# A change to a kernel

A Trainium2 kernel in Tile for eight cores. Each change is traced through the code before it is run; then its result is given, and at the end why.

## The inputs

From the reference program:

~~~python
kernel_name = 'mk_adj_resnorm_d2_adj_r2_9432c3'
~~~

The reference program's inputs, by name, type and shape, before any split over the cores:

~~~text
x: bfloat16 [5120, 64]
adj: bfloat16 [5120, 5120]
L0_gnn_W_u: bfloat16 [64, 64]
L0_gnn_diag_u: bfloat16 [2048]
L0_gnn_par_u: bfloat16 [2]
L0_gnn_W_i: bfloat16 [64, 64]
L0_gnn_diag_i: bfloat16 [3072]
L0_gnn_par_i: bfloat16 [2]
L0_gnn_ln_gamma: bfloat16 [64]
L0_gnn_ln_beta: bfloat16 [64]
L1_gnn_W: bfloat16 [64, 64]
L1_gnn_b: bfloat16 [64]
~~~

## The kernel

This version passes the check below.

~~~python
from concourse import bass, mybir
BF = mybir.dt.bfloat16
F32 = mybir.dt.float32
ALU = mybir.AluOpType
ACTF = mybir.ActivationFunctionType
ENG = mybir.EngineType
AX = mybir.AxisListType
SHARD = ("core_a", "core_b", "hbm")
GROUPS = [list(range(8))]
EPS = 1e-5
TINY = 1e-12
G1 = 384
def input_shard_spec():
    return {"x": (SHARD, None), "adj": (None, SHARD)}
def kernel(tc, ins, outs):
    nc = tc.nc
    V, S, T, P, Y = nc.vector, nc.scalar, nc.tensor, nc.gpsimd, nc.sync
    out = outs[0]
    adj = ins["adj"]
    with (
        tc.sbuf_pool(name="big", bufs=1) as big,
        tc.sbuf_pool(name="work", bufs=1) as wk,
        tc.psum_pool(name="ps", bufs=1) as ps,
    ):
        A = big.tile([128, 40, 640], BF, name="A")
        AT = big.tile([128, 5, 40, 128], BF, name="AT")
        eall = big.tile([128, 8, 5 * 65], BF, name="eall")
        recv = [big.tile([128, 8, 64], BF, name=f"recv{a}") for a in range(5)]
        zall = [big.tile([128, 8, 64], BF, name=f"zall{a}") for a in range(5)]
        gath = [big.tile([32, 8, 256], BF, name=f"gath{i}") for i in range(5)]
        def bank(n, shape, dt, name):
            return ps.tile(shape, dt, name=name, tag=f"b{n}")
        xb = wk.tile([128, 5, 64], BF, name="xb")
        d40 = wk.tile([40, 128], BF, name="d40")
        wui = wk.tile([64, 2, 64], BF, name="wui")
        par = wk.tile([128, 4], BF, name="par")
        gd = wk.tile([128, 2, 128], BF, name="gd")
        bb = wk.tile([128, 64], BF, name="bb")
        w1 = wk.tile([128, 128], BF, name="w1")
        xt = wk.tile([128, 3, 128], BF, name="xt")
        def load(g, lo, hi, a0=0, a1=5):
            r0 = 640 * g
            Y.dma_start(out=A[:, 5 * g + a0 : 5 * g + a1, lo:hi],
                        in_=adj[r0 + 128 * a0 : r0 + 128 * a1, lo:hi].rearrange("(a p) c -> p a c", p=128))
        manual = tc.manual_schedule(engines={ENG.PE, ENG.DVE, ENG.Activation, ENG.SP, ENG.Pool})
        manual.__enter__()
        vpid = nc.vector.partition_id()
        P.dma_start(out=d40[0:16, :], in_=ins["L0_gnn_diag_u"][:].rearrange("(r p) -> r p", p=128))
        P.dma_start(out=d40[16:40, :], in_=ins["L0_gnn_diag_i"][:].rearrange("(r p) -> r p", p=128))
        P.dma_start(out=par[:, 0:2], in_=ins["L0_gnn_par_u"][:].partition_broadcast(128))
        idx = wk.tile([128, 136], BF, name="idx")
        P.memset(idx[:], 1.0)
        P.affine_select(idx[:], idx[:], pattern=[[1, 136]], base=-8, channel_multiplier=-1,
                        compare_op=ALU.is_equal, fill=0.0)
        ident = idx[:, 8:136]
        Y.dma_start(out=xb[:], in_=ins["x"][:, :].rearrange("(a p) f -> p a f", p=128))
        load(0, 0, G1)
        Y.dma_start(out=par[:, 2:4], in_=ins["L0_gnn_par_i"][:].partition_broadcast(128))
        Y.dma_start(out=wui[:, 0, :], in_=ins["L0_gnn_W_u"][:, :])
        Y.dma_start(out=wui[:, 1, :], in_=ins["L0_gnn_W_i"][:, :])
        for g in range(1, 4):
            load(g, 0, G1)
        for i, n in enumerate(("L0_gnn_ln_gamma", "L0_gnn_ln_beta")):
            Y.dma_start(out=gd[:, i, 0:64], in_=ins[n][:].partition_broadcast(128))
        for r in range(2):
            Y.dma_start(out=w1[64 * r : 64 * r + 64, 64 * r : 64 * r + 64], in_=ins["L1_gnn_W"][:, :])
        Y.dma_start(out=bb[:], in_=ins["L1_gnn_b"][:].partition_broadcast(128))
        S.preload_act_table(ACTF.Sqrt)
        coll = tc.collective(
            replica_groups=GROUPS,
            shared_outs=[eall[:], *[r[:] for r in recv], *[z[:] for z in zall], *[g[:] for g in gath]],
            sems=16,
        )
        cc = coll.__enter__()
        sem_e, sem_g, sem_h, sem_z = cc.sems[0], cc.sems[1:6], cc.sems[6:11], cc.sems[11:16]
        junk = wk.tile([128, 512], BF, name="junk")
        V.memset(junk[:], 0.0)
        idd = wk.tile([40, 2, 40], BF, name="idd")
        V.memset(idd[:], 0.0)
        V.tensor_copy(idd[0:16, 0, :], ident[0:16, 0:40])
        V.tensor_tensor(idd[:, 1, :], ident[0:40, 0:40], idd[:, 0, :], ALU.subtract)
        V.memset(w1[0:64, 64:128], 0.0)
        V.memset(w1[64:128, 0:64], 0.0)
        epsc = wk.tile([128, 1], F32, name="epsc")
        P.memset(epsc[:], EPS)
        cb = wk.tile([128, 128], BF, name="cb")
        P.memset(cb[:], 0.0)
        P.memset(cb[0:64, 0:64], -1.0 / 64)
        P.memset(cb[64:128, 64:128], -1.0 / 64)
        P.tensor_tensor(cb[:], cb[:], ident, ALU.add)
        def warm(n, b=7):
            if n == 0:
                return
            pj = bank(b, [128, 512], F32, "pj")
            for _ in range(n):
                T.matmul(pj[:], lhsT=junk[:, 0:128], rhs=junk[:], start=True, stop=True, skip_group_check=True)
        C1, C2 = [0, 1, 2], [3, 4]
        def transposes(cs, k, b0, b1, defer=False, parts=((0, 5),)):
            n = len(cs)
            tp = [bank(b, [128, n, 5, 64], BF, "tp") for b in (b0, b1)]
            for a in range(5):
                for ci, c in enumerate(cs):
                    for r in range(2):
                        h = slice(64 * r, 64 * r + 64)
                        T.transpose(tp[r][:, ci, a, :], A[h, 5 * k + a, 128 * c : 128 * c + 128],
                                    ident[h, h], tile_position=(64 * r, 0))
            def evac():
                for r, copy in enumerate((V.tensor_copy, S.copy)):
                    for lo, hi in parts:
                        copy(AT[:, cs[0] : cs[-1] + 1, 5 * k + lo : 5 * k + hi, 64 * r : 64 * r + 64], tp[r][:, :, lo:hi, :])
            if defer:
                return evac
            evac()
        warm(3)
        pxx = bank(2, [64, 5, 128], BF, "pxx")
        for a in range(5):
            T.transpose(pxx[:, a, :], xb[:, a, :], ident)
        xt5 = wk.tile([64, 5, 128], BF, name="xt5")
        S.copy(xt5[:], pxx[:])
        warm(1)
        pd = bank(0, [128, 2, 40], F32, "pd")
        T.matmul(pd[:], lhsT=d40[:], rhs=idd[:], start=True, stop=True)
        warm(2)
        eown = wk.tile([128, 5, 65], BF, name="eown")
        V.memset(eown[:, :, 64:65], 1.0)
        xm = wk.tile([128, 5], F32, name="xm")
        V.tensor_reduce(xm[:], xb[:], AX.X, ALU.add)
        V.tensor_scalar(xm[:], xm[:], 1.0 / 64, None, ALU.mult)
        xc = wk.tile([128, 5, 64], F32, name="xc")
        V.tensor_tensor(xc[:], xb[:], xm[:].unsqueeze(2).to_broadcast([128, 5, 64]), ALU.subtract)
        wsum = wk.tile([64, 2], F32, name="wsum")
        V.tensor_reduce(wsum[:], wui[:], AX.X, ALU.add)
        pp = wk.tile([128, 2], F32, name="pp")
        V.tensor_tensor(pp[:], par[:, 0:4:2], par[:, 1:4:2], ALU.mult)
        V.tensor_scalar(wsum[:], wsum[:], 1.0 / 64, None, ALU.mult)
        dloc = wk.tile([128, 2, 5], F32, name="dloc")
        def diag(i):
            V.tensor_scalar(dloc[:, i, :], pd[:, i, bass.ds(vpid * 5, 5)], pp[:, i : i + 1], None, ALU.mult)
        diag(0)
        wc = wk.tile([64, 2, 64], BF, name="wc")
        V.tensor_tensor(wc[:], wui[:], wsum[:].unsqueeze(2).to_broadcast([64, 2, 64]), ALU.subtract)
        diag(1)
        pu = bank(1, [128, 5, 64], F32, "pu")
        pi = bank(3, [128, 5, 64], F32, "pi")
        for i, py_ in ((1, pi), (0, pu)):
            for a in range(5):
                T.matmul(py_[:, a, :], lhsT=xt5[:, a, :], rhs=wc[:, i, :], start=True, stop=True, skip_group_check=True)
        ev0 = transposes(C1, 0, 4, 5, True)
        yu = wk.tile([128, 5, 64], F32, name="yu")
        for a in range(5):
            S.activation(yu[:, a, :], pu[:, a, :], ACTF.Copy, scale=dloc[:, 0, a : a + 1])
        for a in range(5):
            V.scalar_tensor_tensor(xc[:, a, :], pi[:, a, :], dloc[:, 1, a : a + 1], xc[:, a, :], ALU.mult, ALU.add)
        V.tensor_tensor(eown[:, :, 0:64], yu[:], xc[:], ALU.add)
        inc = cc.remote_dma_broadcast_einops(
            eall[:], eown[:].rearrange("p a f -> p (a f)"), remote_sem=sem_e, repeat="R p f -> S p R f"
        )
        cc.wait_inc(sem_e, inc, acquire=[eall[:]])
        gate = wk.tile([1, 64], BF, name="gate")
        Y.dma_start(out=gate[:], in_=eown[0:1, 4, 0:64])
        for g in range(4, 7):
            load(g, 0, G1)
        load(7, 0, G1, 0, 3)
        load(7, 0, G1, 3, 5)
        for g in range(8):
            load(g, G1, 640)
        first = [True]
        def pass1(cs, k):
            for a in range(5):
                for c in cs:
                    T.matmul(
                        pt[:, 65 * c : 65 * c + 65], lhsT=A[:, 5 * k + a, 128 * c : 128 * c + 128],
                        rhs=eall[:, k, 65 * a : 65 * a + 65],
                        start=first[0], stop=(k == 7 and a == 4), skip_group_check=True,
                    )
                    first[0] = False
        ev0()
        transposes(C1, 1, 6, 7)
        warm(1, 2)
        transposes(C1, 2, 2, 0)
        warm(3, 1)
        transposes(C1, 3, 4, 5)
        pt = bank(7, [128, 400], F32, "pt")
        t = wk.tile([128, 5, 64], BF, name="t")
        ptv = pt[:, 0:325].rearrange("p (c f) -> p c f", f=65)
        gcol = wk.tile([128, 1], F32, name="gcol")
        bcol = wk.tile([128, 1], F32, name="bcol")
        cwb = wk.tile([128, 2, 128], BF, name="cwb")
        rs = wk.tile([128, 194], BF, name="rs")
        rg = wk.tile([128, 2, 2, 65], BF, name="rg")
        X = wk.tile([128, 5, 64], F32, name="X")
        x2c = wk.tile([128, 5, 65], F32, name="x2c")
        def params_a():
            P.tensor_copy(gd[:, :, 64:128], gd[:, :, 0:64])
            P.tensor_copy(cwb[:, 1, :], cb[:])
            P.memset(rg[:, :, :, 64:65], 0.0)
            P.memset(x2c[:, :, 64:65], (64 * EPS) ** 0.5)
            pg = bank(6, [128, 2, 128], BF, "pg")
            for i in range(2):
                T.transpose(pg[:, i, :], gd[:, i, :], ident)
            pxp = bank(0, [128, 3, 128], BF, "pxp")
            for q in range(3):
                n = 128 if q < 2 else 64
                T.transpose(pxp[0:n, q, :], xb[:].rearrange("p a f -> p (a f)")[:, 128 * q : 128 * q + n], ident)
            pcw = bank(2, [128, 128], F32, "pcw")
            T.matmul(pcw[:], lhsT=cb[:], rhs=w1[:], start=True, stop=True)
            V.tensor_copy(bcol[:], pg[:, 1, 0:1])
            V.tensor_copy(gcol[:], pg[:, 0, 0:1])
            S.activation(xt[:, 0:2, :], pxp[:, 0:2, :], ACTF.Identity, scale=2.0, bias=bcol[:, 0:1])
            S.activation(xt[0:64, 2, :], pxp[0:64, 2, :], ACTF.Identity, scale=2.0, bias=bcol[0:64, 0:1])
            V.tensor_copy(cwb[:, 0, :], pcw[:])
            V.tensor_scalar(rg[:, 1, :, 0:64], pcw[:].rearrange("p (a f) -> p a f", a=2), gcol[:, 0:1], None, ALU.mult)
            P.tensor_scalar(rg[:, 0, :, 0:64], cb[:].rearrange("p (a f) -> p a f", a=2), gcol[:, 0:1], None, ALU.mult)
        def params_b():
            pX = bank(1, [128, 2, 2, 128], F32, "pX")
            pX4 = bank(3, [128, 2, 64], F32, "pX4")
            for q in range(2):
                T.matmul(pX[:, q, :, :], lhsT=xt[:, q, :], rhs=cwb[:], start=True, stop=True, skip_group_check=True)
            T.matmul(pX4[:], lhsT=xt[0:64, 2, :], rhs=cwb[0:64, :, 0:64], start=True, stop=True)
            S.copy(X[:, 0:4, :].rearrange("p (q a) f -> p q (a f)", q=2), pX[:, :, 0, :])
            S.copy(X[:, 4, :], pX4[:, 0, :])
            V.tensor_copy(x2c[:, 0:4, 0:64].rearrange("p (q a) f -> p q a f", q=2), pX[:, :, 1, :].rearrange("p q (a f) -> p q a f", a=2))
            V.tensor_copy(x2c[:, 4, 0:64], pX4[:, 1, :])
            for w in range(2):
                P.tensor_tensor(rs[:, 65 * w : 65 * w + 65], rg[:, w, 0, :], rg[:, w, 1, :], ALU.add)
            P.tensor_tensor(rs[:, 130:194], ident[:, 0:64], ident[:, 64:128], ALU.add)
        params_a()
        warm(2, 1)
        for k in range(4):
            pass1(C1, k)
            if k == 1:
                params_b()
        for k, (b0, b1) in ((4, (2, 0)), (5, (4, 5)), (6, (1, 3)), (7, (2, 0))):
            transposes(C1, k, b0, b1)
            pass1(C1, k)
        V.tensor_copy(t[:, 0:3, :], ptv[:, 0:3, 0:64])
        ph0 = [bank(b, [128, 4, 64], F32, f"ph0{b}") for b in (0, 2)]
        ph1 = bank(1, [128, 8, 64], F32, "ph1")
        ph = {0: lambda k: ph0[k // 4][:, k % 4, :], 1: lambda k: ph1[:, k, :]}
        pht = {1: ph1}
        opened = set()
        def pass2(a, k, cs, last):
            for c in cs:
                o = (a, k // 4 if a == 0 else 0)
                T.matmul(ph[a](k), lhsT=AT[:, c, 5 * k + a, :], rhs=t[:, c, :],
                         start=(o not in opened), stop=(last and k == 7 and c == cs[-1]), skip_group_check=True)
                opened.add(o)
        rot = ((3, 4), (5, 6))
        for ks, early in (((0,), (0,)), ((1,), (1, 2, 3)), ((2, 3), (4, 5)), ((4, 5), (6,)), ((6,), (7,))):
            for k in ks:
                transposes(C2, k, *rot[k % 2])
            for k in ks:
                pass1(C2, k)
            if 6 in ks:
                pass1(C2, 7)
                V.tensor_copy(t[:, 3:5, :], ptv[:, 3:5, 0:64])
                transposes(C2, 7, *rot[1], parts=((0, 1), (1, 5)))
            for k in early:
                for a in range(2):
                    pass2(a, k, C1, False)
        for a, b in ((2, 3), (3, 4), (4, 2)):
            pht[a] = bank(b, [128, 8, 64], F32, f"ph{a}")
            ph[a] = lambda k, p=pht[a]: p[:, k, :]
        hs = [wk.tile([128, 8, 64], BF, name=f"hs{a}") for a in range(5)]
        def hs_out(a):
            if a == 0:
                for copy, r in ((V.tensor_copy, 0), (S.copy, 1)):
                    copy(hs[a][:, 4 * r : 4 * r + 4, :], ph0[r][:])
            else:
                (V.tensor_copy if a == 1 else S.copy)(hs[a][:], pht[a][:])
            inc = cc.remote_dma_broadcast_einops(recv[a][:], hs[a][:], remote_sem=sem_h[a], rearrange="R p S f -> S p R f")
            cc.wait_inc(sem_h[a], inc, acquire=[recv[a][:]])
        for k in range(7):
            pass2(0, k, C2, False)
        pass2(0, 7, C2, True)
        hs_out(0)
        for k in range(8):
            pass2(1, k, C2, True)
        hs_out(1)
        deg = wk.tile([128, 5], F32, name="deg")
        V.tensor_scalar(deg[:].unsqueeze(2), ptv[:, :, 64:65], 1.0, None, ALU.add)
        pos = wk.tile([128, 5], F32, name="pos")
        V.tensor_scalar(pos[:], deg[:], 0.0, None, ALU.is_gt)
        dinv = wk.tile([128, 5], F32, name="dinv")
        V.tensor_scalar(dinv[:], deg[:], 1e-30, None, ALU.max)
        S.activation(dinv[:], dinv[:], ACTF.Sqrt)
        tiny = wk.tile([128, 5], F32, name="tiny")
        V.tensor_scalar(tiny[:], pos[:], -TINY, TINY, ALU.mult, ALU.add)
        def p2(a, ks):
            for k in ks:
                pass2(a, k, C1 + C2, True)
        L = [dict() for _ in range(5)]
        def ln_a(a):
            d = L[a]
            d["pb"] = bank((5, 6, 0, 6, 5)[a], [128, 322], F32, "pb")
            pht = d["pb"][:, 0:128]
            for s in range(0, 8, 2):
                T.matmul(pht, lhsT=recv[a][:, s : s + 2, :].rearrange("p s f -> p (s f)"), rhs=ident,
                         start=(s == 0), stop=(s == 6))
            d["htb"] = wk.tile([128, 128], BF, name=f"htb{a}")
            S.copy(d["htb"][:], pht)
        def ln_b(a):
            d = L[a]
            pst = d["pst"] = d["pb"][:, 128:322]
            T.matmul(pst, lhsT=d["htb"][:], rhs=rs[:], start=True, stop=True)
            st = d["st"] = wk.tile([128, 4], F32, name=f"st{a}")
            d["q"] = wk.tile([128, 65], F32, name=f"lq{a}")
        def ln_h(a):
            d = L[a]
            pst, st = d["pst"], d["st"]
            hh = wk.tile([128, 64], F32, name=f"hh{a}")
            S.activation(hh[:], pst[:, 130:194], ACTF.Square, accum_out=st[:, 3:4])
        def ln_t(a):
            st = L[a]["st"]
            S.activation(st[:, 0:1], st[:, 3:4], ACTF.Sqrt, bias=epsc[:, 0:1], scale=1.0 / 64)
        def ln_u(a):
            d = L[a]
            d["u"] = wk.tile([128, 65], F32, name=f"lu{a}")
            V.scalar_tensor_tensor(d["u"][:], x2c[:, a, :], d["st"][:, 0:1], d["pst"][:, 0:65], ALU.mult, ALU.add)
        def ln_q(a):
            d = L[a]
            u, st = d["u"], d["st"]
            V.scalar_tensor_tensor(d["q"][:], u[:], 1.0, u[:], ALU.mult, ALU.mult, accum_out=st[:, 2:3])
        def ln_s(a):
            st = L[a]["st"]
            S.activation(st[:, 1:2], st[:, 2:3], ACTF.Sqrt, scale=1.0 / 64)
        def ln_v(a):
            d = L[a]
            st = d["st"]
            d["yv"] = wk.tile([128, 64], F32, name=f"yv{a}")
            V.scalar_tensor_tensor(d["yv"][:], X[:, a, :], st[:, 0:1], d["pst"][:, 65:129], ALU.mult, ALU.add)
        def ln_r(a):
            st = L[a]["st"]
            V.reciprocal(st[:, 1:2], st[:, 1:2])
        def ln_z(a):
            d = L[a]
            z = d["z"] = wk.tile([128, 64], BF, name=f"z{a}")
            V.tensor_scalar(z[:], d["yv"][:], d["st"][:, 1:2], dinv[:, a : a + 1], ALU.mult, ALU.mult)
            inc = cc.remote_dma_broadcast_einops(zall[a][:], z[:], remote_sem=sem_z[a], repeat="R p f -> S p R f")
            cc.wait_inc(sem_z[a], inc, acquire=[zall[a][:]])
        p2(2, range(7))
        ln_a(0)
        p2(2, (7,))
        V.reciprocal(dinv[:], dinv[:])
        V.tensor_tensor(dinv[:], dinv[:], pos[:], ALU.mult)
        V.tensor_tensor(dinv[:], dinv[:], tiny[:], ALU.add)
        rdeg = wk.tile([128, 5], F32, name="rdeg")
        V.reciprocal(rdeg[:], dinv[:])
        x1 = wk.tile([128, 5, 64], F32, name="x1")
        def resid(a):
            P.tensor_scalar(x1[:, a, :], L[a]["u"][:, 0:64], L[a]["st"][:, 1:2], rdeg[:, a : a + 1], ALU.mult, ALU.mult)
        pyb = [bank(b, [128, 2, 64], F32, f"py{b}") for b in (3, 1, 7, 4)]
        home = ((0, 0), (1, 0), (2, 0), (0, 1), (3, 0))
        py = [pyb[b][:, i, :] for b, i in home]
        started = set()
        def acc(c, lhsT, rhs, last=False):
            b = home[c][0]
            T.matmul(py[c], lhsT=lhsT, rhs=rhs, start=(b not in started), stop=last, skip_group_check=True)
            started.add(b)
        def own(a):
            acc(a, ident, L[a]["z"][:])
        def pass3(a, c, k, last=False):
            acc(c, A[:, 5 * k + a, 128 * c : 128 * c + 128], zall[a][:, k, :], last)
        def p3(a, ks):
            for k in ks:
                for c in range(5):
                    pass3(a, c, k)
        p2(3, range(2))
        ln_b(0)
        hs_out(2)
        epsd = wk.tile([128, 5], F32, name="epsd")
        P.tensor_tensor(epsd[:], rdeg[:], rdeg[:], ALU.mult)
        P.tensor_scalar(epsd[:], epsd[:], EPS, None, ALU.mult)
        wb = wk.tile([128, 5, 64], BF, name="wb")
        P.tensor_tensor(wb[:], bb[:].unsqueeze(1).to_broadcast([128, 5, 64]), rdeg[:].unsqueeze(2).to_broadcast([128, 5, 64]), ALU.mult)
        ln_h(0)
        ln_t(0)
        ln_a(1)
        p2(3, range(2, 8))
        ln_b(1)
        ln_u(0)
        ln_q(0)
        ln_v(0)
        ln_s(0)
        ln_h(1)
        ln_t(1)
        ln_r(0)
        ln_z(0)
        hs_out(3)
        p2(4, (0,))
        ln_a(2)
        ln_u(1)
        ln_q(1)
        ln_s(1)
        ln_v(1)
        p2(4, range(1, 8))
        ln_b(2)
        ln_r(1)
        hs_out(4)
        ln_z(1)
        resid(0)
        resid(1)
        ln_h(2)
        ln_t(2)
        ln_u(2)
        ln_q(2)
        for c in range(5):
            acc(c, ident, wb[:, c, :])
        own(0)
        p3(0, range(3))
        ln_a(3)
        ln_s(2)
        ln_v(2)
        ln_r(2)
        ln_z(2)
        resid(2)
        p3(0, range(3, 6))
        ln_b(3)
        ln_h(3)
        ln_t(3)
        p3(0, (6,))
        ln_a(4)
        p3(0, (7,))
        own(1)
        p3(1, (0, 1))
        ln_u(3)
        ln_q(3)
        ln_v(3)
        ln_b(4)
        ln_s(3)
        ln_h(4)
        ln_t(4)
        ln_r(3)
        ln_z(3)
        ln_u(4)
        ln_q(4)
        ln_v(4)
        ln_s(4)
        ln_r(4)
        ln_z(4)
        resid(3)
        resid(4)
        p3(1, range(2, 8))
        own(2)
        p3(2, range(8))
        own(3)
        def p3c(a, c, ks=range(8)):
            for k in ks:
                pass3(a, c, k, a == 4 and k == 7)
        for c in range(3):
            p3c(3, c)
        own(4)
        p3c(3, 3)
        fin = wk.tile([128, 5, 64], BF, name="fin")
        fs = wk.tile([128, 4, 5], F32, name="fs")
        def fin_ops(a):
            u = wk.tile([128, 64], F32, name=f"u{a}")
            w = wk.tile([128, 64], F32, name=f"w{a}")
            bn = wk.tile([128, 6], F32, name=f"bn{a}")
            mv = wk.tile([128, 2], F32, name=f"mv{a}")
            f = [fs[:, j, a : a + 1] for j in range(4)]
            by_bn = a == 1
            def st():
                if by_bn:
                    V.bn_stats(bn[:], u[:])
                else:
                    S.activation(w[:], u[:], ACTF.Square, bias=f[0], scale=-64.0, accum_out=f[2])
            def sq():
                if by_bn:
                    S.activation(f[3], mv[:, 1:2], ACTF.Sqrt, bias=epsd[:, a : a + 1])
                else:
                    S.activation(f[3], f[2], ACTF.Sqrt, bias=epsd[:, a : a + 1], scale=1.0 / 64**3)
            def fin_():
                eng = V
                if by_bn:
                    eng.tensor_scalar(fin[:, a, :], u[:], mv[:, 0:1], f[3], ALU.subtract, ALU.mult)
                else:
                    eng.tensor_scalar(fin[:, a, :], u[:], f[1], f[3], ALU.add, ALU.mult)
            return dict(
                u=lambda: V.scalar_tensor_tensor(u[:], py[a], 0.0, x1[:, a, :], ALU.max, ALU.add, accum_out=f[0]),
                st=st,
                ag=lambda: V.bn_aggr(mv[:], bn[:]),
                sq=sq,
                mn=lambda: (V if a == 0 else P).tensor_scalar(f[1], f[0], -1.0 / 64, None, ALU.mult),
                rc=lambda: V.reciprocal(f[3], f[3]),
                fin=fin_,
            )
        ov = out[:, :].rearrange("(k n) f -> k n f", k=8)
        def gather(i):
            inc = cc.remote_dma_broadcast_einops(
                gath[i][:], fin[:, i, :], remote_sem=sem_g[i], repeat="R (q j) f -> S q R (j f)", sizes={"j": 4}
            )
            cc.wait_inc(sem_g[i], inc, acquire=[gath[i][:]])
            Y.dma_start(out=ov[:, 128 * i : 128 * i + 128, :].rearrange("k (q j) f -> q k (j f)", j=4), in_=gath[i][:])
        fo = [fin_ops(c) for c in range(5)]
        def do(*seq):
            for op, n in seq:
                fo[n][op]()
                if op == "fin":
                    gather(n)
        p3c(4, 0)
        do(("u", 0), ("st", 0))
        p3c(4, 1)
        do(("u", 1), ("mn", 0))
        p3c(4, 2)
        do(("u", 2), ("sq", 0), ("st", 1), ("st", 2), ("mn", 2))
        p3c(4, 3)
        do(("u", 3), ("ag", 1), ("rc", 0), ("mn", 3), ("sq", 1), ("fin", 0), ("sq", 2), ("rc", 1), ("st", 3), ("fin", 1), ("sq", 3), ("rc", 2))
        p3c(3, 4)
        p3c(4, 4)
        do(("u", 4), ("mn", 4), ("fin", 2), ("st", 4), ("rc", 3), ("fin", 3), ("sq", 4), ("rc", 4), ("fin", 4))
        coll.__exit__(None, None, None)
        manual.__exit__(None, None, None)
~~~

## The check

Each version is built for the chip and then run in the instruction-level simulator with its race detector on. The run must end, and the outputs must be finite and agree with the reference within bounds. A version can fail by a data race, a semaphore race, a deadlock, NaN or inf, wrong values, a read of memory that it has not written, or a refusal by the build. The simulator fills memory that was never written with NaN and refuses most reads of bytes that still belong to an earlier tile. Tile gives a tile its slot at its first write; tiles of one tag take their slots in the order in which the code first writes them, while other ready work may be reordered; a deadlock over slots is found when the kernel is built.

## Change 1, to the kernel above

~~~diff
--- before.py
+++ after.py
@@ -100,10 +100,10 @@
             tp = [bank(b, [128, n, 5, 64], BF, "tp") for b in (b0, b1)]
             for a in range(5):
                 for ci, c in enumerate(cs):
-                    for r in range(2):
-                        h = slice(64 * r, 64 * r + 64)
-                        T.transpose(tp[r][:, ci, a, :], A[h, 5 * k + a, 128 * c : 128 * c + 128],
-                                    ident[h, h], tile_position=(64 * r, 0))
+                    for q in (0, 2, 1, 3):
+                        h = slice(32 * q, 32 * q + 32)
+                        T.transpose(tp[q // 2][:, ci, a, 32 * (q % 2) : 32 * (q % 2) + 32], A[h, 5 * k + a, 128 * c : 128 * c + 128],
+                                    ident[h, h], tile_position=(32 * q, 0))
             def evac():
                 for r, copy in enumerate((V.tensor_copy, S.copy)):
                     for lo, hi in parts:
~~~

### Trace

1. The diff has one hunk, in `transposes`. `for r in range(2)` with 64-row slices becomes `for q in (0, 2, 1, 3)` with 32-row slices. The output becomes `tp[q // 2][:, ci, a, 32 * (q % 2) : ...]`, and `tile_position` becomes `(32 * q, 0)`. It touches `A`, `ident`, the two PSUM tiles per call and the PE queue. The evacuation lines, tags and semaphores are unchanged.

2. Does the new indexing still write the right values?
   - For q=0, h is 0:32 and the output is `tp[0][:, ci, a, 0:32]`.
   - For q=2, h is 64:96, into `tp[1]` 0:32.
   - For q=1, h is 32:64, into `tp[0]` 32:64.
   - For q=3, h is 96:128, into `tp[1]` 32:64.
   
   The evacuation sends `tp[r]` to AT columns 64r to 64r+63. Row 32q+j therefore lands at column 64(q//2)+32(q%2)+j = 32q+j, so the layout is as before.

3. Are the operands legal? The input is [32, 128] and `ident[h, h]` is a [32, 32] diagonal block that starts at the same partition. The output is [128, 32] from partition 0, so the column tile is 0. The row positions are 0, 32, 64 and 96, and each matches its operand's start partition. The Trainium skill's TensorE page lists these four starts as valid. The dtype is bf16 on both sides, as a transpose requires.

4. Is every element written before it is read? For C1 a tile has 3 * 5 * 64 = 960 bf16 elements, 1920 bytes, inside one 2 KiB bank. For C2 it has 2 * 5 * 64 = 640 elements, 1280 bytes. Both halves of 64 are filled for every (ci, a), so the evacuation meets no unwritten word. Each run is 32 elements, 64 bytes, starting at a multiple of 64 bytes, so the two-slot pairing of 2-byte transposes stays aligned.

5. Do the transposes lose data by clearing written-bits? Clearing affects bits, not bytes, and a bf16 transpose overwrites. Nothing accumulates in `tp`, so this closes.

6. Who shares a bank now? In the first call, `ev0 = transposes(C1, 0, 4, 5, True)`, `tp[0]` is in b4 and `tp[1]` in b5. The (a=0, c=0) trip runs:
   - q=0, row tile 0, to b4;
   - q=2, row tile 64, to b5;
   - q=1, row tile 32, to b4;
   - q=3, row tile 96, to b5.
   
   The next trip (c=1) starts again with row tile 0 to b4. Before the change, b4 took only row tile 0 and b5 only row tile 64. Now each bank takes two row tiles.

7. Can q=0 and q=1 be in flight together? They use disjoint row groups, 0:32 and 32:64. The skill's TensorE page says matmuls on different row tiles run concurrently, with starts about 4 ns apart. Only q=2, also on another row group, lies between them. The order (0, 2, 1, 3) makes neighbours alternate banks but leaves no wait between q=0 and q=1. Completion in program order does not keep their writes apart in time.

8. Does anything serialise the pair? The skill's PSUM page says that different row tiles may not access one bank at the same time, that software must synchronise them, and that two TensorE writes from different row tiles of one tiling mode into one bank × quadrant raise a collision. The outputs cover partitions 0:128, so all four quadrants are shared. Disjoint columns do not help, because the collision is per bank × quadrant. Tile gives two TensorE instructions queue order only, and its exception is exactly this case. `manual_schedule` lists PE, and no added line waits. The suspicion stands.

9. Is the pattern repeated? The middle call (k=4, banks 2 and 0) has 15 (a, c) trips of four, and the last, `transposes(C2, 7, *rot[1], ...)` on banks 5 and 6, has 10. Each puts row tiles 0 and 32 in one bank and 64 and 96 in the other.

10. Do the readers change? `ev0` and `evac` read whole tiles through V and S after the last transposes, with dependencies tracked per tile. The PE instruction count doubles per call, but no increment or wait count is written by hand here. Slot order per tag is unchanged, so no deadlock arises.

11. Weighing: values, legality and coverage hold. The one fault is two row tiles writing one PSUM bank with only queue order between them, from the first transposes on. It should be reported as a bank conflict. What remains uncertain is whether the detector treats interleaved row tiles as concurrent.

Verdict before the run: it fails with a data race (chance of passing: 23 in 100).

### Result

The version failed with a data race.

~~~text
concourse.bass_interp.WorkerRaceCondition: Worker process crashed during simulation: 1 (exit code 1), 2 (exit code 1), 3 (exit code 1), 4 (exit code 1), 5 (exit code 1), 6 (exit code 1), 7 (exit code 1)
Worker 1 raised bass_rust.PsumBankConflict: PSUM bank conflict (core 0): PE WRITE(tp_219) and the earlier PE WRITE(tp_219) both use PSUM bank 5, partitions 0-31, and nothing orders them: the earlier instruction is PE instruction #46 and engine PE is only synchronized with PE instructions through #20. PSUM collision: two Tensor Engine matmuls from different row tiles (stationary operands at SBUF partitions 0 and 32, tiling mode 32x128) write the same PSUM bank quadrant (partitions 0-127 and 0-127) without ordering. The PE array runs different row tiles of one tiling mode concurrently; on trn2 t [cut]
Prior Instruction I-221 :  PE Matmult out=[dt.bfloat16@tp_219_set:[[960, 128], [1, 32]]] in=[dt.bfloat16@idx_136_set+8:[[136, 32], [1, 32]], dt.bfloat16@A_103_set:[[25600, 32], [1, 128]]] start_tensor_calc=True stop_tensor_calc=True is_transpose=True tile_size=(32, 128) tile_position=(0, 0) ldweights=False  layer=timed_kernel
Current Instruction I-223 :  PE Matmult out=[dt.bfloat16@tp_219_set+32:[[960, 128], [1, 32]]] in=[dt.bfloat16@idx_136_set+4392:[[136, 32], [1, 32]], dt.bfloat16@A_103_set+819200:[[25600, 32], [1, 128]]] start_tensor_calc=True stop_tensor_calc=True is_transpose=True tile_size=(32, 128) tile_position=(32, 0) ldweights=False  layer=timed_kernel
Prior Instruction Traceback:
File "kernel.py", line 148, in kernel
ev0 = transposes(C1, 0, 4, 5, True)
File "kernel.py", line 105, in transposes
T.transpose(tp[q // 2][:, ci, a, 32 * (q % 2) : 32 * (q % 2) + 32], A[h, 5 * k + a, 128 * c : 128 * c + 128],
~~~

## Trying a fix

Steps 6 to 8 found this fault. I-221 (q=0, position 0) and I-223 (q=1, position 32) write `tp_219` in PSUM bank 5; the later write is synchronized only through PE #20, while the earlier is #46. A repair can order them; evacuating between halves needs no extra bank.

~~~diff
--- before.py
+++ after.py
@@ -98,15 +98,22 @@
         def transposes(cs, k, b0, b1, defer=False, parts=((0, 5),)):
             n = len(cs)
-            tp = [bank(b, [128, n, 5, 64], BF, "tp") for b in (b0, b1)]
-            for a in range(5):
-                for ci, c in enumerate(cs):
-                    for q in (0, 2, 1, 3):
-                        h = slice(32 * q, 32 * q + 32)
-                        T.transpose(tp[q // 2][:, ci, a, 32 * (q % 2) : 32 * (q % 2) + 32], A[h, 5 * k + a, 128 * c : 128 * c + 128],
-                                    ident[h, h], tile_position=(32 * q, 0))
+            def half(p):
+                tp = [bank(b, [128, n, 5, 32], BF, "tp") for b in (b0, b1)]
+                for a in range(5):
+                    for ci, c in enumerate(cs):
+                        for q in (p, p + 2):
+                            h = slice(32 * q, 32 * q + 32)
+                            T.transpose(tp[q // 2][:, ci, a, :], A[h, 5 * k + a, 128 * c : 128 * c + 128],
+                                        ident[h, h], tile_position=(32 * q, 0))
+                return tp
+            def drain(p, tp):
+                for r, copy in enumerate((V.tensor_copy, S.copy)):
+                    o = 64 * r + 32 * p
+                    for lo, hi in parts:
+                        copy(AT[:, cs[0] : cs[-1] + 1, 5 * k + lo : 5 * k + hi, o : o + 32], tp[r][:, :, lo:hi, :])
+            tp0 = half(0)
             def evac():
-                for r, copy in enumerate((V.tensor_copy, S.copy)):
-                    for lo, hi in parts:
-                        copy(AT[:, cs[0] : cs[-1] + 1, 5 * k + lo : 5 * k + hi, 64 * r : 64 * r + 64], tp[r][:, :, lo:hi, :])
+                drain(0, tp0)
+                drain(1, half(1))
             if defer:
                 return evac
~~~

Each PSUM tile now takes one row tile. The second half's tiles reuse the tags only after V and S have read the first half's, which orders the PE writes through those reads. Each tile holds at most 960 bytes, and the four column offsets 0, 64, 32 and 96 fill `AT`. The risk is slot order in the deferred call; its second half sits inside `ev0`, after the first drain, so no cycle is expected. Chance of passing: 86 in 100.

The patched version passed the check.

The pass confirms that one row tile per PSUM tile, with the evacuation between the halves, ends the conflict and keeps the values right; the patched version was not run on a chip. The patch cures the fault and keeps all four 32-row transposes. It gives up the order (0, 2, 1, 3) within a trip, makes the second half's transposes wait for the first half's evacuation, and doubles the copies per call.

## Why change 1 failed

The rule that decides the case is on the Trainium skill's PSUM page: different row tiles of one tiling mode may not write one bank × quadrant without synchronisation. Before the change, `tp[r]` with `tile_position=(64 * r, 0)` gave each row tile its own PSUM tile and so its own bank.

The chip has this hazard too: the PSUM page reports error 1004 at four or more fp32 columns per matmul for such pairs, measured on trn2, and these writes are 32 bf16 columns, 16 words wide. Carrying the matmul figure over to transposes is an inference. This kernel on a chip: not run.

The trace in hindsight. The forecast was right, and by the right cause. Steps 6 to 8 decided it. Recounted: 3 * 5 * 64 = 960 elements or 1920 bytes, 2 * 5 * 64 = 640 or 1280 bytes, 15 and 10 trips. The result settles the doubt left in step 11, whether interleaved row tiles count as concurrent: the detector does report q=0 against q=1 although q=2 lies between them. Steps 6 and 9 name banks by their tags. The write with `tile_position=(0, 0)` is q=0, so `tp_219` is `tp[0]`, tag b4, and the message places it in bank 5: a tag's number is not the bank's number. The "banks 2 and 0" and "banks 5 and 6" of step 9 are therefore tags; that two row tiles share one bank in each call stays true, and the verdict does not rest on the numbers. No second fault showed: the patched version passed with 32-row transposes in every call.

To carry over. When a PE transpose or matmul is split into smaller row tiles, check that no two row positions of one tiling mode write one PSUM bank × quadrant, or that a wait or an explicit drain, such as a wait on the bank's evacuation, stands between two that do; disjoint columns, or another row tile's instruction in between, do not order them.
